# A change to a kernel

A Trainium2 kernel in Tile for eight cores. Each change is traced through the code before it is run; then its result is given, and at the end why.

## The inputs

From the reference program:

~~~python
kernel_name = 'mk_vit_tower_postln_d2_tok_img1024_r4_f86a9c'
~~~

The reference program's inputs, by name, type and shape, before any split over the cores:

~~~text
x: bfloat16 [32, 3, 96, 96]
L0_tok_W: bfloat16 [256, 768]
L0_tok_b: bfloat16 [256]
L0_tok_cls_token: bfloat16 [1, 1, 256]
L0_tok_pos_embedding: bfloat16 [1, 37, 256]
L0_attn_q_heads: bfloat16 [256, 256]
L0_attn_k_heads: bfloat16 [256, 256]
L0_attn_v_heads: bfloat16 [256, 256]
L0_attn_output_proj: bfloat16 [256, 256]
L0_ffn_Wr: bfloat16 [8, 256]
L0_ffn_We: bfloat16 [8, 256, 256]
L1_attn_w_q: bfloat16 [16, 64, 256]
L1_attn_w_k: bfloat16 [16, 64, 256]
L1_attn_w_v: bfloat16 [16, 64, 256]
L1_attn_w_o: bfloat16 [1024, 256]
L1_ffn_w_gate: bfloat16 [1024, 256]
L1_ffn_w_up: bfloat16 [1024, 256]
L1_ffn_w_down: bfloat16 [256, 1024]
~~~

## The kernel

This version passes the check below.

~~~python
import numpy as np
import ml_dtypes
from concourse import mybir
import concourse.bass as bass
BF = mybir.dt.bfloat16
F32 = mybir.dt.float32
F16 = mybir.dt.float16
ACT = mybir.ActivationFunctionType
ALU = mybir.AluOpType
AX = mybir.AxisListType.X
NEG = -1.0e30
T = 148
S = 37
def input_shard_spec():
    return {"x": (("core_a", "core_b", "hbm"), None, None, None)}
def _constants():
    c = np.zeros((128, 576), np.float32)
    c[:, 0:128] = np.eye(128)
    for i in range(2):
        c[0:S, 128 + 64 * i:128 + 64 * i + S] = np.eye(S)
    r = np.arange(S)
    for i in range(2):
        c[S, 128 + 64 * i + S:128 + 64 * i + 64] = 1.0
    c[S, 256:256 + S] = -1.0
    c[0:S, 256:256 + S] = np.where(r[None, :] <= r[:, None], 0.0, NEG)
    for b in range(4):
        c[0:S, 336 + S * b:336 + S * b + S] = np.eye(S)
        c[S, 336 + S * b] = 1.0
        c[S + 1, 336 + S * b + 1:336 + S * b + S] = 1.0
    t = np.arange(74)
    c[0:74, 488:488 + 74] = (t[:, None] < t[None, :]) & (t[:, None] // S == t[None, :] // S)
    return c.astype(ml_dtypes.bfloat16)
def _max_constants():
    c = np.zeros((128, 128 + S), np.float32)
    r = np.arange(S)
    spare = [64 * i + t for i in range(2) for t in range(S, 64)][:S]
    for i in range(2):
        c[64 * i:64 * i + S, 64 * i:64 * i + 64] = 1.0
        c[64 * i:64 * i + S, 128:128 + S] = np.eye(S)
        c[spare, 64 * i + r] = 1.0
    c[spare, 128:128 + S] = np.where(r[:, None] <= r[None, :], 0.0, NEG)
    return c.astype(ml_dtypes.bfloat16)
def kernel(tc, ins, outs):
    nc = tc.nc
    ins = {k: v[(slice(None),) * len(v.shape)] for k, v in ins.items()}
    out = outs[0][:, :, :].flatten_outer_dims()
    V, A, P, PE, SP = nc.vector, nc.scalar, nc.gpsimd, nc.tensor, nc.sync
    def bc(ap, shape):
        return ap.to_broadcast(shape)
    def view(ap, dims, off=0):
        return bass.AP(ap.tensor, ap.offset + off, [list(ap.ap[0])] + [list(d) for d in dims])
    ET = mybir.EngineType
    with tc.sbuf_pool(name="w", bufs=1) as wp, tc.sbuf_pool(name="a", bufs=1) as ap_, \
            tc.sbuf_pool(name="rot", bufs=2) as rp, tc.psum_pool(name="ps", bufs=1) as pp, \
            tc.manual_schedule(engines={ET.Pool, ET.PE, ET.DVE, ET.Activation}):
        def bk(i, dt=F32, name="bk"):
            return pp.tile([128, 512 if dt == F32 else 1024], dt, name=name, tag=f"b{i}")
        xn = wp.tile([72, 1536], BF, name="xn")
        SP.dma_start(out=xn[:], in_=ins["x"].rearrange("b c (h p) w -> (b c h) (p w)", p=16))
        cst = wp.tile([128, 576], BF, name="cst")
        A.dma_start(out=cst[:], in_=nc.inline_tensor(_constants(), name="kconst")[:, :])
        A.preload_act_table_set("natural_log_exp_and_others")
        def wT(name, key2d, rows, cols):
            t = wp.tile([128, cols // 128 * rows], BF, name=name)
            SP.dma_start_transpose(out=t[:].rearrange("p (a r) -> p a r", r=rows), in_=key2d)
            return t
        wtok = wT("wtok", ins["L0_tok_W"], 256, 768)
        add = wp.tile([39, 256], BF, name="add")
        A.dma_start(out=add[0:S, :], in_=ins["L0_tok_pos_embedding"][0, :, :])
        A.dma_start(out=add[S:S + 1, :], in_=ins["L0_tok_cls_token"][0, :, :])
        A.dma_start(out=add[S + 1:S + 2, :], in_=ins["L0_tok_b"].unsqueeze(0))
        wq0 = wT("wq0", ins["L0_attn_q_heads"], 256, 256)
        wk0 = wT("wk0", ins["L0_attn_k_heads"], 256, 256)
        cmx = wp.tile([128, 128 + S], BF, name="cmx")
        SP.dma_start(out=cmx[:], in_=nc.inline_tensor(_max_constants(), name="kmaxconst")[:, :])
        wv0 = wT("wv0", ins["L0_attn_v_heads"], 256, 256)
        wo0 = wT("wo0", ins["L0_attn_output_proj"], 256, 256)
        wr = wp.tile([8, 256], BF, name="wr")
        SP.dma_start(out=wr[:], in_=ins["L0_ffn_Wr"])
        ws = [wT("wg", ins["L1_ffn_w_gate"], 1024, 256), wT("wu", ins["L1_ffn_w_up"], 1024, 256)]
        we = wp.tile([128, 2, 8, 256], BF, name="we")
        for ic in range(2):
            SP.dma_start(out=we[:, ic], in_=ins["L0_ffn_We"][:, ic * 128:ic * 128 + 128, :].rearrange("e p f -> p e f"))
        wq1 = wT("wq1", ins["L1_attn_w_q"].rearrange("h d c -> (h d) c"), 1024, 256)
        wk1 = wT("wk1", ins["L1_attn_w_k"].rearrange("h d c -> (h d) c"), 1024, 256)
        ws.append(wT("wd", ins["L1_ffn_w_down"], 256, 1024))
        wv1 = wT("wv1", ins["L1_attn_w_v"].rearrange("h d c -> (h d) c"), 1024, 256)
        wo1 = wp.tile([128, 8, 256], BF, name="wo1")
        SP.dma_start(out=wo1[:], in_=ins["L1_attn_w_o"].rearrange("(a p) c -> p a c", p=128))
        ident = cst[:, 0:128]
        idp = cst[:, 128:256]
        maskq = cst[:, 256:256 + S]
        bones = cmx[:, 0:128]
        id2 = cmx[:, 128:128 + S]
        sel = cst[0:39, 336:336 + T]
        lt = cst[0:74, 488:562]
        pT = ap_.tile([128, 6, T], BF, name="pT")
        h0 = ap_.tile([128, 2, 4, 64], F16, name="h0")
        h2 = ap_.tile([128, 2, 4, 64], F16, name="h2")
        qT = ap_.tile([128, 4, 4, 64], F16, name="qT")
        kT = ap_.tile([128, 4, 4, 64], F16, name="kT")
        q1 = ap_.tile([128, 8, 4, 64], F16, name="q1")
        k1 = ap_.tile([128, 8, 4, 64], F16, name="k1")
        wq0p = wp.tile([128, 2, 16, 32], BF, name="wq0p")
        wk0p = wp.tile([128, 2, 16, 32], BF, name="wk0p")
        v0 = ap_.tile([128, 2, 16, 17], F16, name="v0")
        v1 = ap_.tile([128, 2, 16, 65], F16, name="v1")
        pt0 = ap_.tile([128, 32 * S + 32], F16, name="pt0")
        pt1 = ap_.tile([128, 2, 16 * S + 32], F16, name="pt1")
        eps = wp.tile([128, 1], F32, name="eps")
        id16 = wp.tile([128, 128], F16, name="id16")
        id32 = wp.tile([128, 128], F32, name="id32")
        ones32 = wp.tile([128, 128], F32, name="ones32")
        xr = wp.tile([72, 6, 16, 16], BF, name="xr")
        m1536 = wp.tile([128, 74], F16, name="m1536")
        id127 = wp.tile([128, 128], F32, name="id127")
        def pad(t):
            return t.rearrange("p a b t -> p (a b) t")[:, :, S:64]
        P.memset(wq0p[:].rearrange("p a h d -> p (a h) d")[:, :, 16:32], 0.0)
        P.memset(view(pT[:], [[T, 6], [S, 4]]), 0.0)
        P.memset(wk0p[:].rearrange("p a h d -> p (a h) d")[:, :, 16:32], 0.0)
        P.memset(pad(h0[:]), 0.0)
        P.memset(eps[:], 1e-5)
        P.tensor_copy(xr[:, 5], view(xn[:], [[96, 16], [1, 16]], 16 * 5))
        P.tensor_copy(id16[:], ident)
        P.memset(pad(qT[:]), 0.0)
        P.memset(pad(kT[:]), 0.0)
        P.memset(v0[:, :, :, 16:17], 1.0)
        P.memset(pt0[:, 32 * S:], 1.0)
        P.memset(pt1[:, :, 16 * S:], 1.0)
        P.memset(ones32[:], 1.0)
        P.tensor_copy(wk0p[:, :, :, 0:16].rearrange("p a h d -> p (a h) d"), wk0[:].rearrange("p (h d) -> p h d", d=16))
        P.memset(pad(h2[:]), 0.0)
        P.memset(v1[:, :, :, 64:65], 1.0)
        P.memset(pad(q1[:]), 0.0)
        P.memset(pad(k1[:]), 0.0)
        P.tensor_copy(id32[:], ident)
        P.memset(m1536[:], -1536.0)
        wz = wp.tile([128, 512], BF, name="wz")
        V.memset(wz[:], 0.0)
        def warm(b, n, cols=512):
            t = bk(b, name="warm")
            for _ in range(n):
                PE.matmul(t[:, 0:cols], wz[:, 0:128], wz[:, 0:cols], start=True, stop=True)
        warm(7, 6)
        V.tensor_copy(xr[:, 0:3], view(xn[:], [[16, 3], [96, 16], [1, 16]]))
        A.copy(xr[:, 3:5], view(xn[:], [[16, 2], [96, 16], [1, 16]], 48))
        pbs = []
        for half in range(2):
            pb = bk(half, BF, "pb")
            for wpi in range(6):
                PE.transpose(pb[:, wpi * 72:wpi * 72 + 72],
                             xr[:, wpi, half * 8:half * 8 + 8, :].rearrange("p a b -> p (a b)"), ident[0:72, 0:72])
            pbs.append(pb)
        def mask_mm(t, m, n8):
            PE.matmul(t[:, 0:n8 * S], idp, bc(m.unsqueeze(1), [128, n8, S]), start=True, stop=False)
        sb4 = [bk(4 + j, name="s0") for j in range(4)]
        for j in range(2):
            mask_mm(sb4[j], maskq, 8)
        for half in range(2):
            for c in range(3):
                src = view(pbs[half][:], [[18, 4], [1, 6], [72, 6]], c * 6)
                dst = view(pT[:], [[S, 4], [6, 6], [1, 6]], (c * 2 + half) * T + 1)
                if half == 0:
                    V.tensor_copy(dst, src)
                else:
                    A.copy(dst, src)
        V.tensor_copy(wq0p[:, :, :, 0:16].rearrange("p a h d -> p (a h) d"), wq0[:].rearrange("p (h d) -> p h d", d=16))
        hb_ = [bk(2 + ec, name="hps") for ec in range(2)]
        for ks in ((0, 2, 4), (1, 3, 5)):
            for ec in range(2):
                for k in ks:
                    PE.matmul(hb_[ec][:, 0:T], wtok[:, k * 256 + ec * 128:k * 256 + ec * 128 + 128], pT[:, k, :],
                              start=(k == 0), stop=False)
                if ks[0] == 1:
                    PE.matmul(hb_[ec][:, 0:T], add[:, ec * 128:ec * 128 + 128], sel, start=False, stop=True)
        V.tensor_copy(h0[:, 0, :, 0:S], hb_[0][:, 0:T].rearrange("p (b t) -> p b t", t=S))
        A.copy(h0[:, 1, :, 0:S], hb_[1][:, 0:T].rearrange("p (b t) -> p b t", t=S))
        z = [None, None]
        def ztok(p):
            z[p] = bk(0 if p == 0 else 6, name="z1")
            PE.matmul(z[p][0:74, 0:256], wz[:, 0:74], wz[:, 0:256], start=True, stop=False)
            for ic in range(2):
                PE.matmul(z[p][0:74, ic * 128:ic * 128 + 128], h0c[:, ic, p * 74:p * 74 + 74], id16[:], start=False, stop=False)
        for j in range(2, 4):
            mask_mm(sb4[j], maskq, 8)
        n = 0
        for gg in range(2):
            for w, dst in ((wq0p, qT), (wk0p, kT)):
                b_ = bk((1, 2, 3, 1)[n], name="qk")
                for g2 in range(2):
                    g = gg * 2 + g2
                    for ic in range(2):
                        PE.matmul(b_[:, g2 * T:g2 * T + T], w[:, ic, 4 * g:4 * g + 4, :].rearrange("p h d -> p (h d)"),
                                  h0[:, ic, :, 0:S], start=(ic == 0), stop=(ic == 1))
                d = dst[:, gg * 2:gg * 2 + 2, :, 0:S].rearrange("p a b t -> p (a b) t")
                sr = b_[:, 0:2 * T].rearrange("p (a t) -> p a t", t=S)
                if n % 2 == 0:
                    V.tensor_copy(d, sr)
                else:
                    A.copy(d, sr)
                n += 1
        negm = ap_.tile([128, 4, 8], BF, name="negm")
        a0 = ap_.tile([128, 2, 256], F16, name="a0")
        def heads0(banks, lw, rw, first, last):
            for p in range(2):
                for g in range(4):
                    for i in range(2):
                        for j in range(4):
                            PE.matmul(banks[j][64 * i:64 * i + 64, (p * 4 + g) * S:(p * 4 + g) * S + S],
                                      lw[32 * j:32 * j + 16, g, 2 * p + i, :], rw[32 * j:32 * j + 16, g, 2 * p + i, 0:S],
                                      start=(first and p == 0 and g == 0), stop=(last and p == 1 and g == 3))
        wsum = ap_.tile([128, 3, 4], F32, name="wsum")
        wabs = ap_.tile([128, 1024], BF, name="wabs")
        NS = (4, 4, 4)
        def abs_act(k, c):
            n = 2048 // NS[k]
            A.activation(wabs[:, 0:n], ws[k][:, c * n:c * n + n], ACT.Abs, accum_out=wsum[:, k, c:c + 1])
        dneg = ap_.tile([128, 4, 8, S], BF, name="dneg")
        def neg_max(nm, sb, dn, eng):
            V.tensor_reduce(out=nm, in_=sb[:, 0:8 * S].rearrange("p (h k) -> p h k", k=S),
                            axis=AX, op=ALU.max, negate=True)
            if eng is not None:
                diag(nm, dn, eng)
        def diag(nm, dn, eng):
            eng.tensor_tensor(out=dn, in0=bc(nm.unsqueeze(2), [128, 8, S]), in1=bc(id2.unsqueeze(1), [128, 8, S]),
                              op=ALU.mult)
        def values0(p, t):
            for ic in range(2):
                PE.matmul(t, h0[:, ic, 2 * p:2 * p + 2, :].rearrange("p a b -> p (a b)"),
                          wv0[:, ic * 256:ic * 256 + 256], start=(ic == 0), stop=(ic == 1))
        def v0_dst(p):
            return v0[:, p, :, 0:16]
        vb0 = bk(0, name="vb")
        values0(0, vb0[:, 0:256])
        A.copy(v0_dst(0), vb0[:, 0:256].rearrange("p (h d) -> p h d", d=16))
        h0c = ap_.tile([128, 2, T], F16, name="h0c")
        A.copy(h0c[:].rearrange("p a (b t) -> p (a b) t", t=S), h0[:].rearrange("p a b t -> p (a b) t")[:, :, 0:S])
        heads0(sb4, qT, kT, False, True)
        for j in range(4):
            neg_max(negm[:, j, :], sb4[j], dneg[:, j], P if j < 2 else None)
        for j in (2, 3):
            diag(negm[:, j, :], dneg[:, j], V)
        st4 = [bk(1 + j, name="st0") for j in range(4)]
        heads0(st4, kT, qT, True, False)
        def exp0(j):
            PE.matmul(st4[j][:, 0:8 * S], bones, dneg[:, j], start=False, stop=True)
            A.activation(pt0[:, j * 8 * S:(j + 1) * 8 * S], st4[j][:, 0:8 * S], ACT.Exp, scale=0.25)
        obs = [bk(7, name="o0"), None]
        def pv0(p, j):
            for g in range(4):
                h = 4 * g + j
                for i in range(2):
                    c0 = (j * 8 + p * 4 + g) * S
                    PE.matmul(obs[p][64 * i:64 * i + 64, h * 17:h * 17 + 17], pt0[64 * i:64 * i + S, c0:c0 + 64],
                              v0[64 * i:64 * i + S, p, h, :], start=True, stop=True)
        exp0(0)
        vb1 = bk(5, name="vb")
        values0(1, vb1[:, 0:256])
        V.tensor_copy(v0_dst(1), vb1[:, 0:256].rearrange("p (h d) -> p h d", d=16))
        ztok(0)
        for j in (2, 1, 3):
            exp0(j)
        pv0(0, 0)
        pv0(0, 2)
        pv0(0, 1)
        pv0(0, 3)
        abs_act(0, 0)
        abs_act(0, 1)
        rs0 = ap_.tile([128, 2, 16], F32, name="rs0")
        aT = ap_.tile([128, 2, T], F16, name="aT")
        obs[1] = bk(5, name="o0")
        for j in range(4):
            pv0(1, j)
        ztok(1)
        o3s = [obs[p][:, 0:272].rearrange("p (h d) -> p h d", d=17) for p in range(2)]
        for p in range(2):
            V.reciprocal(rs0[:, p, :], o3s[p][:, :, 16])
            V.tensor_tensor(out=a0[:, p, :].rearrange("p (h d) -> p h d", d=16), in0=o3s[p][:, :, 0:16],
                            in1=bc(rs0[:, p, :].unsqueeze(2), [128, 16, 16]), op=ALU.mult)
            tb = bk(2 + p, F16, "at")
            for ic in range(2):
                PE.transpose(tb[:, ic * 128:ic * 128 + 128], a0[:, p, ic * 128:ic * 128 + 128], id16[:])
            if p == 0:
                warm(4, 1)
            A.copy(view(aT[:], [[T, 2], [S, 2], [1, S]], p * 74), view(tb[:], [[128, 2], [64, 2], [1, S]]))
        wb_ = bk(1, BF, "wrb")
        for ic in range(2):
            PE.transpose(wb_[:, ic * 8:ic * 8 + 8], wr[:, ic * 128:ic * 128 + 128], ident[0:8, 0:8])
        abs_act(0, 2)
        for p in range(2):
            for ic in range(2):
                PE.matmul(z[p][0:74, 0:256], aT[:, ic, p * 74:p * 74 + 74], wo0[:, ic * 256:ic * 256 + 256],
                          start=False, stop=(ic == 1))
        ide5 = wp.tile([128, 128], F32, name="ide5")
        P.tensor_scalar(out=ide5[:], in0=ident, scalar1=1e-5, scalar2=0.0, op0=ALU.mult, op1=ALU.add)
        lneps = wp.tile([74, 1], F32, name="lneps")
        P.memset(lneps[:], float(np.log(1e-5)))
        P.tensor_scalar(out=id127[:], in0=ident, scalar1=127.0, scalar2=0.0, op0=ALU.mult, op1=ALU.add)
        wrT = ap_.tile([128, 2, 8], BF, name="wrT")
        V.tensor_copy(wrT[:].rearrange("p a e -> p (a e)"), wb_[:, 0:16])
        def ln_rstd(rs):
            A.activation(rs[:, 1:2], rs[:, 0:1], ACT.Exp, scale=-0.5)
        def ln_stats(zz, nm, fill=None, st6=None, rstd=True):
            mv = rp.tile([74, 2], F32, name=nm + "mv")
            rs = rp.tile([74, 2], F32, name=nm + "rs")
            if st6 is None:
                st6 = rp.tile([74, 6], F32, name=nm + "s")
                V.bn_stats(out=st6[:], in_=zz)
            if fill is not None:
                next(fill)
            V.bn_aggr(out=mv[:], in_=st6[:])
            A.activation(rs[:, 0:1], mv[:, 1:2], ACT.Ln, bias=eps[0:74, :])
            if rstd:
                ln_rstd(rs)
            return mv, rs
        def ln_apply(zz, dst, mr):
            V.tensor_scalar(out=dst, in0=zz, scalar1=mr[0][:, 0:1], scalar2=mr[1][:, 1:2],
                            op0=ALU.subtract, op1=ALU.mult)
        wmean = ap_.tile([128, 3], F32, name="wmean")
        winv = ap_.tile([128, 3], F32, name="winv")
        qw = [[wp.tile([128, 1024], BF, name=f"qw{k}{ic}") for ic in range(2)] for k in range(3)]
        def wmean_mm(k, b):
            mb = bk(b, name="wm")
            PE.matmul(mb[:, 0:NS[k]], ones32[:], wsum[:, k, 0:NS[k]], start=True, stop=True)
            return mb
        def wmean_of(k, mb):
            tot = rp.tile([128, 1], F32, name="wtot")
            V.tensor_reduce(out=tot[:], in_=mb[:, 0:NS[k]], axis=AX, op=ALU.add)
            yield
            V.tensor_scalar(out=wmean[:, k:k + 1], in0=tot[:], scalar1=1.0 / 262144.0, scalar2=1e-5,
                            op0=ALU.mult, op1=ALU.max)
            yield
            V.reciprocal(winv[:, k:k + 1], wmean[:, k:k + 1])
            yield
        def tern_a(k, ic, eng=P):
            eng.tensor_scalar(out=qw[k][ic][:], in0=ws[k][:, ic * 1024:ic * 1024 + 1024], scalar1=winv[:, k:k + 1],
                            scalar2=192.0, op0=ALU.mult, op1=ALU.add)
        def tern_b(k, ic):
            V.tensor_scalar(out=qw[k][ic][:], in0=qw[k][ic][:], scalar1=191.0, scalar2=193.0, op0=ALU.max, op1=ALU.min)
        def tern_c(k, ic):
            P.tensor_scalar(out=qw[k][ic][:], in0=qw[k][ic][:], scalar1=1.0, scalar2=-192.0, op0=ALU.mult, op1=ALU.add)
        h1b = ap_.tile([74, 2, 256], F16, name="h1b")
        h1T = ap_.tile([128, 2, T], F16, name="h1T")
        zz = [z[p][0:74, 0:256] for p in range(2)]
        ms = [ln_stats(zz[p], "ln1") for p in range(2)]
        for p in range(2):
            ln_apply(zz[p], h1b[:, p, :], ms[p])
        warm(2, 4)
        abs_act(0, 3)
        ye = [ap_.tile([74, 5, 256], F16, name=f"ye{p}") for p in range(2)]
        lbs, wks = [None, None], [None, None]
        ybs = {}
        def trans1(p):
            tb = bk(4 - p, F16, name="h1t")
            for ic in range(2):
                PE.transpose(tb[:, ic * 74:ic * 74 + 74], h1b[:, p, ic * 128:ic * 128 + 128], id16[0:74, 0:74])
            A.copy(h1T[:, :, p * 74:p * 74 + 74], tb[:, 0:148].rearrange("p (a t) -> p a t", a=2))
        def logits(p):
            lbs[p] = bk(7 if p == 0 else 5, name="lg")
            for ic in range(2):
                PE.matmul(lbs[p][0:74, 0:8], h1T[:, ic, p * 74:p * 74 + 74], wrT[:, ic, :], start=(ic == 0), stop=(ic == 1))
        def gate():
            G = [{}, {}]
            for p in range(2):
                G[p]["m8"] = rp.tile([74, 8], F32, name="m8")
                V.max(out=G[p]["m8"][:], in_=lbs[p][0:74, 0:8])
            for p in range(2):
                nv1 = rp.tile([74, 1], F32, name="nv1")
                V.tensor_scalar(out=nv1[:], in0=G[p]["m8"][:, 0:1], scalar1=-1.0, scalar2=None, op0=ALU.mult)
                mk = rp.tile([74, 8], BF, name="mk")
                V.tensor_scalar(out=mk[:], in0=lbs[p][0:74, 0:8], scalar1=G[p]["m8"][:, 1:2], scalar2=None, op0=ALU.is_ge)
                ex = rp.tile([74, 8], F32, name="ex")
                A.activation(ex[:], lbs[p][0:74, 0:8], ACT.Exp, bias=nv1[:])
                cm = bk(1 + p, name="cm")
                PE.matmul(cm[0:74, 0:8], lt, mk[:], start=True, stop=True)
                G[p].update(ex=ex, cm=cm)
            mb0 = G[1]["cm"][:, 16:20]
            PE.matmul(mb0, ones32[:], wsum[:, 0, :], start=True, stop=True)
            w0 = wmean_of(0, mb0)
            for p in range(2):
                we_ = rp.tile([74, 8], F32, name="we_")
                den = rp.tile([74, 1], F32, name="den")
                V.scalar_tensor_tensor(out=we_[:], in0=lbs[p][0:74, 0:8], scalar=G[p]["m8"][:, 1:2], in1=G[p]["ex"][:],
                                       op0=ALU.is_ge, op1=ALU.mult, accum_out=den[:])
                G[p].update(we=we_, den=den)
            next(w0)
            for p in range(2):
                rden = rp.tile([74, 1], F32, name="rden")
                V.reciprocal(rden[:], G[p]["den"][:])
                wk = rp.tile([74, 8], F32, name="wk")
                V.scalar_tensor_tensor(out=wk[:], in0=G[p]["cm"][0:74, 0:8], scalar=13.5, in1=G[p]["we"][:],
                                       op0=ALU.is_lt, op1=ALU.mult)
                G[p].update(rden=rden, wk=wk)
            next(w0)
            for p in range(2):
                wkn = rp.tile([74, 8], F32, name="wkn")
                V.tensor_scalar(out=wkn[:], in0=G[p]["wk"][:], scalar1=G[p]["rden"][:], scalar2=None, op0=ALU.mult)
                wks[p] = wkn
            next(w0)
            for ic in range(2):
                tern_a(0, ic)
        YB = (4, 3, 7, 5)
        def experts(p, t):
            yb = bk(YB[t], name="yb")
            for ic in range(2):
                PE.matmul(yb[0:74, :], h1T[:, ic, p * 74:p * 74 + 74],
                          we[:, ic, 2 * t:2 * t + 2, :].rearrange("p a f -> p (a f)"), start=(ic == 0), stop=(ic == 1))
            ybs[p, t] = yb
        def weigh_a(p, t):
            A.activation(ye[p][:, t, :], ybs[p, t][0:74, 0:256], ACT.Copy, scale=wks[p][:, 2 * t:2 * t + 1])
        def weigh_b(p, t, alone=False):
            w, y, src = wks[p][:, 2 * t + 1:2 * t + 2], ye[p][:, t, :], ybs[p, t][0:74, 256:512]
            if alone:
                V.tensor_scalar(out=ye[p][:, 4, :], in0=src, scalar1=w, scalar2=None, op0=ALU.mult)
            else:
                V.scalar_tensor_tensor(out=y, in0=src, scalar=w, in1=y, op0=ALU.mult, op1=ALU.add)
        z2 = [None, None]
        def comb(p, ts, last=True):
            for t in ts:
                PE.matmul(z2[p][0:74, 0:256], id16[0:74, 0:74], ye[p][:, t, :], start=False, stop=(t == ts[-1] and last))
        trans1(0)
        warm(2, 1)
        trans1(1)
        for p in range(2):
            z2[p] = bk(0 if p == 0 else 6, name="z2")
            PE.matmul(z2[p][0:74, 0:256], id16[0:74, 0:74], h1b[:, p, :], start=True, stop=False)
        logits(0)
        logits(1)
        abs_act(1, 0)
        experts(0, 0)
        gate()
        abs_act(1, 1)
        for t in range(1, 4):
            experts(0, t)
        weigh_b(0, 1, True)
        for t in (0, 2, 3, 1):
            weigh_a(0, t)
        for t in (0, 2, 3):
            weigh_b(0, t)
        YB = (1, 2, 4, 7)
        for t in range(4):
            experts(1, t)
        comb(0, (4, 0, 2, 1, 3))
        weigh_b(1, 0, True)
        for t in (1, 2, 3, 0):
            weigh_a(1, t)
        for t in (1, 2, 3):
            weigh_b(1, t)
        comb(1, (4, 1, 2, 0, 3))
        abs_act(1, 2)
        sb2 = [[bk(1 + 2 * p + r, name="s1") for r in range(2)] for p in range(2)]
        for p in range(2):
            for r in range(2):
                mask_mm(sb2[p][r], maskq, 8)
        h2b = ap_.tile([74, 2, 256], F16, name="h2b")
        zz = [z2[p][0:74, 0:256] for p in range(2)]
        ms = []
        for p in range(2):
            ms.append(ln_stats(zz[p], "ln2"))
        abs_act(1, 3)
        warm(5, 3)
        ln_apply(zz[0], h2b[:, 0, :], ms[0])
        ln_apply(zz[1], h2b[:, 1, :], ms[1])
        for ic in range(2):
            tern_b(0, ic)
            tern_c(0, ic)
        for p in range(2):
            if p == 1:
                warm(7, 1)
                mb1 = wmean_mm(1, 5)
            tb = bk(7 if p == 1 else 0, F16, "h2t")
            for ic in range(2):
                PE.transpose(tb[:, ic * 74:ic * 74 + 74], h2b[:, p, ic * 128:ic * 128 + 128], id16[0:74, 0:74])
            A.copy(h2[:, :, 2 * p:2 * p + 2, 0:S], tb[:, 0:148].rearrange("p (a i t) -> p a i t", a=2, i=2))
        for _ in wmean_of(1, mb1):
            pass
        for ic in range(2):
            tern_a(1, ic)
        warm(0, 1)
        abs_act(2, 0)
        abs_act(2, 1)
        n = 0
        for c0, cn in ((0, 3), (3, 3), (6, 2)):
            for w, dst in ((wq1, q1), (wk1, k1)):
                b_ = bk((0, 6, 5, 7, 0, 6)[n], name="qk1")
                for c in range(cn):
                    for ic in range(2):
                        PE.matmul(b_[:, c * T:c * T + T], w[:, ic * 1024 + (c0 + c) * 128:ic * 1024 + (c0 + c) * 128 + 128],
                                  h2[:, ic, :, 0:S], start=(ic == 0), stop=(ic == 1))
                d = dst[:, c0:c0 + cn, :, 0:S].rearrange("p a b t -> p (a b) t")
                sr = b_[:, 0:cn * T].rearrange("p (a t) -> p a t", t=S)
                if n % 2 == 0:
                    V.tensor_copy(d, sr)
                else:
                    A.copy(d, sr)
                n += 1
        dneg1 = ap_.tile([128, 2, 2, 8, S], BF, name="dneg1")
        negm1 = ap_.tile([128, 2, 2, 8], BF, name="negm1")
        a1 = ap_.tile([128, 2, 1024], F16, name="a1")
        rs1 = ap_.tile([128, 2, 16], F32, name="rs1")
        yT = ap_.tile([128, 8, T], F16, name="yT")
        def heads1(banks, p, lw, rw, first, last):
            for c in range(8):
                for i in range(2):
                    for r in range(2):
                        PE.matmul(banks[r][64 * i:64 * i + 64, c * S:c * S + S],
                                  lw[64 * r:64 * r + 64, c, 2 * p + i, :], rw[64 * r:64 * r + 64, c, 2 * p + i, 0:S],
                                  start=(first and c == 0), stop=(last and c == 7))
        def values(p, hh, b, eng):
            b_ = bk(b, name="v1b")
            for ic in range(2):
                PE.matmul(b_[:], h2[:, ic, 2 * p:2 * p + 2, :].rearrange("p a b -> p (a b)"),
                          wv1[:, ic * 1024 + hh * 512:ic * 1024 + hh * 512 + 512], start=(ic == 0), stop=(ic == 1))
            d, src = v1[:, p, hh * 8:hh * 8 + 8, 0:64], b_[:].rearrange("p (h d) -> p h d", d=64)
            if eng is V:
                V.tensor_copy(d, src)
            else:
                A.copy(d, src)
        st2 = [None, None]
        tern_b(1, 0)
        values(0, 0, 5, A)
        abs_act(2, 2)
        abs_act(2, 3)
        for p in range(2):
            heads1(sb2[p], p, q1, k1, False, True)
        neg_max(negm1[:, 0, 0, :], sb2[0][0], dneg1[:, 0, 0], P)
        neg_max(negm1[:, 0, 1, :], sb2[0][1], dneg1[:, 0, 1], None)
        neg_max(negm1[:, 1, 0, :], sb2[1][0], dneg1[:, 1, 0], P)
        diag(negm1[:, 0, 1, :], dneg1[:, 0, 1], V)
        neg_max(negm1[:, 1, 1, :], sb2[1][1], dneg1[:, 1, 1], None)
        diag(negm1[:, 1, 1, :], dneg1[:, 1, 1], V)
        tern_b(1, 1)
        for ic in range(2):
            tern_c(1, ic)
        for p in range(2):
            st2[p] = [bk(((0, 6), (5, 7))[p][r], name="st1") for r in range(2)]
            heads1(st2[p], p, k1, q1, True, False)
        def exps(p):
            for r in range(2):
                PE.matmul(st2[p][r][:, 0:8 * S], bones, dneg1[:, p, r], start=False, stop=True)
                A.activation(pt1[:, p, r * 8 * S:(r + 1) * 8 * S], st2[p][r][:, 0:8 * S], ACT.Exp, scale=0.125)
        values(0, 1, 1, A)
        exps(0)
        mb2 = wmean_mm(2, 2)
        for _ in wmean_of(2, mb2):
            pass
        for ic in range(2):
            tern_a(2, ic)
        values(1, 0, 3, V)
        exps(1)
        GR = ((0, 6), (6, 6), (12, 4))
        z3 = [None, None]
        obs = {}
        def pv(p, gi):
            h0_, hn = GR[gi]
            ob = bk(((0, 6, 2), (7, 1, 5))[p][gi], name="o1")
            for hh in range(hn):
                h = h0_ + hh
                for i in range(2):
                    c0 = ((h % 2) * 8 + h // 2) * S
                    PE.matmul(ob[64 * i:64 * i + 64, hh * 65:hh * 65 + 65], pt1[64 * i:64 * i + S, p, c0:c0 + 64],
                              v1[64 * i:64 * i + S, p, h, :], start=True, stop=True)
            obs[p, gi] = ob[:, 0:hn * 65].rearrange("p (h d) -> p h d", d=65)
        def rec(p, gi):
            h0_, hn = GR[gi]
            V.reciprocal(rs1[:, p, h0_:h0_ + hn], obs[p, gi][:, :, 64])
        def norm(p, gi):
            h0_, hn = GR[gi]
            V.tensor_tensor(out=a1[:, p, h0_ * 64:(h0_ + hn) * 64].rearrange("p (h d) -> p h d", d=64),
                            in0=obs[p, gi][:, :, 0:64],
                            in1=bc(rs1[:, p, h0_:h0_ + hn].unsqueeze(2), [128, hn, 64]), op=ALU.mult)
        yts = [None, None]
        def ytrans(p, gi, b=None, o=None):
            c0, cn = ((0, 3), (3, 3), (6, 2))[gi]
            if b is not None:
                yts[p] = bk(b, F16, "yt")
                o = 0
            else:
                o = c0
            for c in range(cn):
                PE.transpose(yts[p][:, (o + c) * 128:(o + c) * 128 + 128], a1[:, p, (c0 + c) * 128:(c0 + c) * 128 + 128], id16[:])
        def yevac(p, c0, cn, eng=None, o=0):
            (A.copy if eng is None else V.tensor_copy)(view(yT[:], [[T, cn], [S, 2], [1, S]], c0 * T + p * 74),
                                                       view(yts[p][:], [[128, cn], [64, 2], [1, S]], o * 128))
        def proj(p, cs, first=False, last=False):
            if first:
                z3[p] = bk(0 if p == 0 else 6, name="z3")
                PE.matmul(z3[p][0:74, 0:256], id16[0:74, 0:74], h2b[:, p, :], start=True, stop=False)
            for c in cs:
                PE.matmul(z3[p][0:74, 0:256], yT[:, c, p * 74:p * 74 + 74], wo1[:, c, :], start=False,
                          stop=(last and c == 5))
        def norm_act(p, gi, a=0, n=4):
            h0_, hn = GR[gi]
            for h in range(h0_ + a, h0_ + a + n):
                A.activation(a1[:, p, h * 64:h * 64 + 64], obs[p, gi][:, h - h0_, 0:64], ACT.Copy, scale=rs1[:, p, h:h + 1])
        values(1, 1, 4, A)
        for gi in (2, 0, 1):
            pv(0, gi)
        for gi in (2, 0, 1):
            pv(1, gi)
        rec(0, 2)
        norm_act(0, 2)
        rec(0, 0)
        rec(0, 1)
        norm(0, 0)
        rec(1, 2)
        norm(0, 1)
        ytrans(0, 2, 4)
        norm_act(1, 2, 0, 2)
        yevac(0, 6, 2)
        ytrans(0, 0, 3)
        ytrans(0, 1)
        norm_act(1, 2, 2, 2)
        yevac(0, 0, 3)
        yevac(0, 3, 3, o=3)
        proj(0, (6, 7), True)
        warm(2, 1)
        proj(0, (0, 1, 2))
        rec(1, 0)
        rec(1, 1)
        norm(1, 0)
        norm(1, 1)
        for ic in range(2):
            tern_b(2, ic)
            tern_c(2, ic)
        ytrans(1, 2, 4)
        yevac(1, 6, 2)
        ytrans(1, 0, 3, 0)
        yevac(1, 0, 3)
        proj(0, (3, 4, 5), last=True)
        ytrans(1, 1, 5, 0)
        yevac(1, 3, 3, V)
        proj(1, (6, 7, 0, 1, 2, 3, 4), True)
        proj(1, (5,), last=True)
        every = wp.tile([74, 2, 8, 256], BF, name="every")
        mine = wp.tile([74, 2, 256], BF, name="mine")
        dz = ap_.tile([74, 2, 256], F32, name="dz")
        h3 = ap_.tile([74, 2, 256], F32, name="h3")
        xqT = ap_.tile([128, 2, T], BF, name="xqT")
        c3s = ap_.tile([74, 2], F32, name="c3s")
        c3w = ap_.tile([74, 2], F32, name="c3w")
        wd127 = ap_.tile([128, 1], F32, name="wd127")
        P.tensor_scalar(out=wd127[:], in0=wmean[:, 2:3], scalar1=1.0 / 127.0, scalar2=0.0, op0=ALU.mult, op1=ALU.add)
        mg2u = ap_.tile([128, 1], F32, name="mg2u")
        P.tensor_tensor(out=mg2u[:], in0=wmean[:, 0:1], in1=wmean[:, 0:1], op=ALU.mult)
        P.tensor_tensor(out=mg2u[:], in0=mg2u[:], in1=wmean[:, 1:2], op=ALU.mult)
        dbs = [None, None]
        def offset(p):
            dbs[p] = bk((2, 5)[p], name="db")
            for c in range(8):
                PE.matmul(dbs[p][0:74, 0:256], m1536[:], qw[2][c // 4][:, c % 4 * 256:c % 4 * 256 + 256],
                          start=(c == 0), stop=False)
        st = [{}, {}]
        e3 = ap_.tile([74, 2], F32, name="e3")
        def V_bn(p):
            st6 = rp.tile([74, 6], F32, name="ln3s")
            V.bn_stats(out=st6[:], in_=z3[p][0:74, 0:256])
            return st6
        def q_a(p, st6=None, es=True, mid=None):
            mr = st[p]["mr"] = ln_stats(z3[p][0:74, 0:256], "ln3", st6=st6, rstd=False)
            if mid is not None:
                mid()
            q_es(p)
            if es:
                ln_rstd(mr[1])
        def q_es(p):
            mr = st[p]["mr"]
            es = st[p]["es"] = rp.tile([74, 1], F32, name="es")
            A.activation(es[:], mr[1][:, 0:1], ACT.Exp, scale=0.5, bias=lneps[:])
        def q_b(p):
            V.tensor_scalar(out=dz[:, p, :], in0=z3[p][0:74, 0:256], scalar1=st[p]["mr"][0][:, 0:1], scalar2=None,
                            op0=ALU.subtract)
        def q_c(p):
            am = rp.tile([74, 1], F32, name="am")
            V.tensor_reduce(out=am[:], in_=dz[:, p, :], axis=AX, op=ALU.max, apply_absolute_value=True)
            st[p]["am"] = am
        def q_d(p):
            rstd = st[p]["mr"][1][:, 1:2]
            ds = rp.tile([74, 1], F32, name="ds")
            V.tensor_scalar(out=ds[:], in0=st[p]["am"][:], scalar1=st[p]["es"][:], scalar2=1.0 / 127.0,
                            op0=ALU.max, op1=ALU.mult)
            st[p]["ds"] = ds
            isx = rp.tile([74, 1], F32, name="isx")
            P.tensor_tensor(out=isx[:], in0=ds[:], in1=rstd, op=ALU.mult)
            c3 = c3s[:, p:p + 1]
            P.tensor_tensor(out=c3, in0=isx[:], in1=isx[:], op=ALU.mult)
            P.tensor_tensor(out=c3, in0=c3, in1=isx[:], op=ALU.mult)
            P.tensor_tensor(out=c3, in0=c3, in1=mg2u[0:74, :], op=ALU.mult)
            P.tensor_tensor(out=c3w[:, p:p + 1], in0=c3, in1=wd127[0:74, :], op=ALU.mult)
            P.tensor_scalar(out=h3[:, p, :], in0=dz[:, p, :], scalar1=rstd, scalar2=0.0, op0=ALU.mult, op1=ALU.add)
        def q_e(p):
            sx = rp.tile([74, 1], F32, name="sx")
            V.reciprocal(sx[:], st[p]["ds"][:])
            st[p]["sx"] = sx
        def q_f(p):
            xq = rp.tile([74, 256], F16, name="xq")
            if p == 0:
                A.activation(xq[:], dz[:, p, :], ACT.Copy, scale=st[p]["sx"][:], bias=1536.0)
            else:
                V.tensor_scalar(out=xq[:], in0=dz[:, p, :], scalar1=st[p]["sx"][:], scalar2=1536.0, op0=ALU.mult, op1=ALU.add)
            tb = bk(3, F16, "xqt")
            for ic in range(2):
                PE.transpose(tb[:, ic * 74:ic * 74 + 74], xq[:, ic * 128:ic * 128 + 128], id16[0:74, 0:74])
            st[p]["tb"] = tb
        def q_g(p):
            src = st[p]["tb"][:, 0:148].rearrange("p (a t) -> p a t", a=2)
            if p == 0:
                A.activation(xqT[:, :, p * 74:p * 74 + 74], src, ACT.Copy, bias=-1536.0)
            else:
                V.tensor_scalar(out=xqT[:, :, p * 74:p * 74 + 74], in0=src, scalar1=-1536.0, scalar2=None, op0=ALU.add)
        hi = ap_.tile([128, 2, 8, 74], F32, name="hi")
        hm = ap_.tile([128, 2, 74], F32, name="hm")
        r2s, ubs = {}, {}
        def gu_mm(p, half, up):
            b_ = bk((((0, 1), (6, 0)), ((4, 7), (3, 4)))[up][p][half], name="ub" if up else "gb")
            for c in range(4):
                c_ = half * 4 + c
                for ic in range(2):
                    PE.matmul(b_[:, c * 74:c * 74 + 74], qw[up][ic][:, c_ * 128:c_ * 128 + 128],
                              xqT[:, ic, p * 74:p * 74 + 74], start=(ic == 0), stop=(ic == 1))
            if up:
                ubs[p, half] = b_
            else:
                r = r2s[p, half] = rp.tile([128, 296], F32, name=f"r{half}")
                A.activation(r[:], b_[:, 0:296], ACT.Relu)
        def square(p, half):
            r2 = rp.tile([128, 296], F32, name=f"q{half}")
            A.activation(r2[:], r2s[p, half][:], ACT.Square)
            r2s[p, half] = r2
        def hi_mul(p, half):
            V.tensor_tensor(out=hi[:, p, half * 4:half * 4 + 4, :].rearrange("p c t -> p (c t)"), in0=r2s[p, half][:],
                            in1=ubs[p, half][:, 0:296], op=ALU.mult)
        def hi_max(p):
            V.tensor_reduce(out=hm[:, p, :], in_=hi[:, p].rearrange("p c t -> p t c"), axis=AX, op=ALU.max,
                            apply_absolute_value=True)
        hq = ap_.tile([128, 2, 8, 74], F16, name="hq")
        hs = ap_.tile([128, 2, 8, 74], F32, name="hs")
        z4 = ap_.tile([74, 2, 256], F32, name="z4")
        hx = ap_.tile([74, 2], F32, name="hx")
        stp = ap_.tile([74, 2], F32, name="stp")
        hts, shs, bbs = [None, None], [None, None], [None, None]
        def hm_T(p):
            tb = hts[p] = bk((1, 6)[p], name="hmt")
            PE.matmul(tb[0:74, 128:129], ide5[0:74, 0:74], e3[:, p:p + 1], start=True, stop=True)
            PE.transpose(tb[0:74, 0:128], hm[:, p, :], id32[:])
        def h_scale(p):
            V.tensor_reduce(out=hx[:, p:p + 1], in_=hts[p][0:74, 0:129], axis=AX, op=ALU.max)
            sh = shs[p] = rp.tile([74, 1], F32, name="sh")
            V.reciprocal(sh[:], hx[:, p:p + 1])
            P.tensor_tensor(out=stp[:, p:p + 1], in0=hx[:, p:p + 1], in1=c3w[:, p:p + 1], op=ALU.mult)
        def h_bcast(p):
            bbs[p] = bk((7, 0)[p], name="shb")
            PE.matmul(bbs[p][:, 0:74], bc(shs[p][:], [74, 128]), id127[0:74, 0:74], start=True, stop=True)
        def h_quant(p, c0, cn, eng=V):
            b_ = bbs[p]
            if eng is P:
                b_ = rp.tile([128, 74], F32, name="shc")
                A.copy(b_[:], bbs2[:, 0:74])
            eng.tensor_tensor(out=hs[:, p, c0:c0 + cn, :], in0=hi[:, p, c0:c0 + cn, :],
                            in1=bc(b_[:, 0:74].unsqueeze(1), [128, cn, 74]), op=ALU.mult)
            if eng is V:
                hq_of(p, c0, cn)
        def hq_of(p, c0, cn):
            A.activation(hq[:, p, c0:c0 + cn, :], hs[:, p, c0:c0 + cn, :], ACT.Copy, bias=1536.0)
        def down(p, c0, cn):
            for c in range(c0, c0 + cn):
                PE.matmul(dbs[p][0:74, 0:256], hq[:, p, c, :], qw[2][c // 4][:, c % 4 * 256:c % 4 * 256 + 256],
                          start=False, stop=(c == 7))
        zz = [z4[:, p, :] for p in range(2)]
        def z4_of(p):
            V.scalar_tensor_tensor(out=zz[p], in0=dbs[p][0:74, 0:256], scalar=stp[:, p:p + 1], in1=h3[:, p, :],
                                   op0=ALU.mult, op1=ALU.add)
        q_a(0)
        q_b(0)
        q_c(0)
        offset(0)
        st6 = V_bn(1)
        q_d(0)
        q_a(1, st6, es=False, mid=lambda: (q_e(0), q_f(0)))
        q_b(1)
        q_g(0)
        ln_rstd(st[1]["mr"][1])
        for half in range(2):
            gu_mm(0, half, 0)
        q_c(1)
        q_d(1)
        q_e(1)
        q_f(1)
        for half in range(2):
            square(0, half)
        q_g(1)
        for half in range(2):
            gu_mm(0, half, 1)
        hi_mul(0, 0)
        V.reciprocal(e3[:], c3s[:])
        hi_mul(0, 1)
        for half in range(2):
            gu_mm(1, half, 0)
        for half in range(2):
            square(1, half)
            gu_mm(1, half, 1)
        hi_max(0)
        hi_mul(1, 0)
        offset(1)
        hm_T(0)
        hi_mul(1, 1)
        h_scale(0)
        warm(3, 2)
        hi_max(1)
        h_bcast(0)
        bbs2 = bk(1, name="shb2")
        PE.matmul(bbs2[:, 0:74], bc(shs[0][:], [74, 128]), id127[0:74, 0:74], start=True, stop=True)
        hm_T(1)
        warm(3, 2)
        h_quant(0, 4, 4, P)
        h_quant(0, 0, 4)
        hq_of(0, 4, 4)
        h_scale(1)
        h_bcast(1)
        down(0, 0, 8)
        for c0, cn in ((0, 2), (2, 3), (5, 3)):
            h_quant(1, c0, cn)
            down(1, c0, cn)
        z4_of(0)
        m0 = ln_stats(zz[0], "ln4")
        z4_of(1)
        m1 = ln_stats(zz[1], "ln4")
        ln_apply(zz[0], mine[:, 0, :], m0)
        ln_apply(zz[1], mine[:, 1, :], m1)
        ov = out.rearrange("(r p t) c -> p t r c", r=8, p=2)
        with tc.collective(replica_groups=[list(range(8))], shared_outs=[every[:]], sems=2) as cc:
            incs = [cc.remote_dma_broadcast_einops(every[:, p], mine[:, p], remote_sem=cc.sems[p],
                                                   repeat="R p f -> S p R f") for p in range(2)]
            for p in range(2):
                cc.wait_inc(cc.sems[p], incs[p], acquire=[every[:, p]])
                SP.dma_start(out=ov[p], in_=every[:, p])
~~~

## The check

Each version is built for the chip and then run in the instruction-level simulator with its race detector on. The run must end, and the outputs must be finite and agree with the reference within bounds. A version can fail by a data race, a semaphore race, a deadlock, NaN or inf, wrong values, a read of memory that it has not written, or a refusal by the build. The simulator fills memory that was never written with NaN and refuses most reads of bytes that still belong to an earlier tile. Tile gives a tile its slot at its first write; tiles of one tag take their slots in the order in which the code first writes them, while other ready work may be reordered; a deadlock over slots is found when the kernel is built.

## Change 1, to the kernel above

~~~diff
--- before.py
+++ after.py
@@ -242,7 +242,9 @@
         for j in (2, 3):
             diag(negm[:, j, :], dneg[:, j], V)
         st4 = [bk(1 + j, name="st0") for j in range(4)]
+        warm(0, 2)
         heads0(st4, kT, qT, True, False)
+        warm(0, 1)
         def exp0(j):
             PE.matmul(st4[j][:, 0:8 * S], bones, dneg[:, j], start=False, stop=True)
             A.activation(pt0[:, j * 8 * S:(j + 1) * 8 * S], st4[j][:, 0:8 * S], ACT.Exp, scale=0.25)
@@ -530,9 +532,6 @@
         diag(negm1[:, 0, 1, :], dneg1[:, 0, 1], V)
         neg_max(negm1[:, 1, 1, :], sb2[1][1], dneg1[:, 1, 1], None)
         diag(negm1[:, 1, 1, :], dneg1[:, 1, 1], V)
-        tern_b(1, 1)
-        for ic in range(2):
-            tern_c(1, ic)
         for p in range(2):
             st2[p] = [bk(((0, 6), (5, 7))[p][r], name="st1") for r in range(2)]
             heads1(st2[p], p, k1, q1, True, False)
@@ -542,11 +541,11 @@
                 A.activation(pt1[:, p, r * 8 * S:(r + 1) * 8 * S], st2[p][r][:, 0:8 * S], ACT.Exp, scale=0.125)
         values(0, 1, 1, A)
         exps(0)
-        mb2 = wmean_mm(2, 2)
-        for _ in wmean_of(2, mb2):
-            pass
+        w2 = wmean_of(2, wmean_mm(2, 2))
+        next(w2)
+        tern_b(1, 1)
         for ic in range(2):
-            tern_a(2, ic)
+            tern_c(1, ic)
         values(1, 0, 3, V)
         exps(1)
         GR = ((0, 6), (6, 6), (12, 4))
@@ -602,7 +601,11 @@
         rec(0, 2)
         norm_act(0, 2)
         rec(0, 0)
+        next(w2)
         rec(0, 1)
+        next(w2)
+        for ic in range(2):
+            tern_a(2, ic)
         norm(0, 0)
         rec(1, 2)
         norm(0, 1)
~~~

### Trace

1. The hunks, in order.
   - Hunk 1 adds `warm(0, 2)` before `heads0(st4, kT, qT, True, False)` and `warm(0, 1)` after it: two new "warm" tiles under tag b0, written by PE from `wz`.
   - Hunk 2 removes `tern_b(1, 1)` (DVE) and both `tern_c(1, ic)` (Pool) from before the `st2` heads; they touch `qw[1]`.
   - Hunk 3 replaces the exhausted loop over `wmean_of(2, mb2)` with `w2 = wmean_of(2, wmean_mm(2, 2))` and one `next(w2)`, puts `tern_b(1, 1)` and `tern_c(1, ic)` there, and drops `tern_a(2, ic)`. It touches tag b2, `wtot`, `qw[1]`.
   - Hunk 4 adds two `next(w2)` around `rec(0, 1)`, then `tern_a(2, ic)` on Pool. It touches `wmean`, `winv`, `qw[2]`.

2. Tag b0 around hunk 1. Does a live tile sit there? In order, b0 holds `pb` of half 0, then `vb0`, then the two new warm tiles, then `z[0]` from `ztok(0)`. `vb0` is read once, by `A.copy(v0_dst(0), vb0[:, 0:256]...)`, emitted before `heads0(sb4, ...)`. The first warm matmul therefore waits on that copy, and the copy waits only on `values0(0, ...)`, earlier on PE. No cycle is possible there.

3. What follows the warm tiles? `ztok(0)` runs after `exp0(0)` and `values0(1, ...)`, and opens with `PE.matmul(z[p][0:74, 0:256], wz..., start=True, stop=False)`. By the Trainium skill's PSUM page, a first_mm matmul clears the bits of its own bank over the written quadrants and overwrites, so warm data cannot enter z.

4. Can the warm matmuls break the open groups of `st4`? Those sit in banks 1 to 4, opened by `start=True` at p=0, g=0 and closed in `exp0`. The warm writes name bank 0 alone, and the same page limits the clear to the bank containing the output. `wz` was zeroed by `V.memset(wz[:], 0.0)` long before. Shape: 512 fp32 columns, exactly one bank.

5. How far does the generator get? `wmean_mm(2, 2)` is an argument, so its matmul is emitted at once, after `exps(0)`. First `next`: `tot` from `mb`. Second: `wmean[:, 2:3]`. Third: `V.reciprocal(winv[:, 2:3])`, then the last yield. Hunk 3 has one call and hunk 4 two: three in all. None exhausts the generator, so no StopIteration arises.

6. Is `winv[:, 2:3]` written before `tern_a(2, 0)` reads it? The third call precedes the loop in hunk 4, and both accesses are on tiles that are tracked across DVE and Pool. `wmean[:, 2:3]` is read next by `wd127`, far later.

7. Bank 2. Its earlier tenant is `sb2[0][1]` (1 + 0 + 1), last read by the `neg_max(negm1[:, 0, 1, :], ...)` that precedes. The next tenant is `pv(0, 2)`, bank `(0, 6, 2)[2]`. The only reader of `mb` is the reduce in the first `next`, emitted before `pv`; the postponed steps read `tot` in SBUF. So PE's wait for b2 is met by a DVE instruction that does not follow it. Had the reduce been postponed too, DVE's `rec(0, 2)` would sit ahead of it; it was not. `wtot` has two slots and three tiles; the tile for k=0 was finished in `gate()`.

8. `qw[1]`, half by half. `tern_a(1, 0)` and `(1, 1)` on Pool, `tern_b(1, 0)` before the `values(0, 0, 5, A)` call, `tern_b(1, 1)` in its new place, then `tern_c(1, 0)`, `(1, 1)`. Each half still runs a, b, c once. The reader is `gu_mm(p, half, 1)`, long after.

9. Do DVE and Pool wait on each other in a ring? DVE at `tern_b(1, 1)` needs Pool's `tern_a(1, 1)`, emitted before the dneg1 diags. Pool at `tern_c(1, 1)` needs DVE's `tern_b(1, 1)`. Pool at `tern_a(2, 0)` needs DVE's third step; DVE needs it back only at `tern_b(2, 0)`, after `norm(1, 1)`. All edges point backward in emission order. DVE's first `next` waits for PE's mean matmul, which waits for ACT's `abs_act(2, 3)`, also earlier.

10. `qw[2]`: a in hunk 4, then the unchanged `tern_b(2, ic)`, `tern_c(2, ic)`, then `offset(0)`. The order holds. The name `mb2` has no other use. No operand form is new, and Pool still touches only SBUF.

11. Weighing. The riskiest new access is the read of `winv[:, 2:3]` by the moved `tern_a(2, ic)`; the second `next(w2)` of hunk 4 closes it. Next is the new b0 tenancy, closed by `A.copy(v0_dst(0), ...)`. The arithmetic is unchanged, and a pass is forecast.

Verdict before the run: it passes the check (chance of passing: 95 in 100).

### Result

The version passed the check.

## Why change 1 passed

A near version deadlocked:

~~~text
concourse.bass_interp.DeadlockException: Deadlock detected!
Tile o1_974 (needed by I-975, InstMatmult from kernel.py::560) is waiting for a slot of tag 'b2' of pool 'ps' (bufs=1); all of that tag's slots are held by wm_960.
If the tiles on a line above must be live at the same time, raise bufs= for their tag or give some of them another tag.
Core 0, ins I-976, InstMatmult from kernel.py::560 deadlocked waiting for instruction I-975, InstMatmult from kernel.py::560 to start in instruction I-976
Core 0, ins I-977, InstMatmult from kernel.py::560 deadlocked waiting for instruction I-976, InstMatmult from kernel.py::560 to start in instruction I-977
[cut]
~~~

From that version to this one:

~~~diff
--- before.py
+++ after.py
@@ -533,7 +533,4 @@
         neg_max(negm1[:, 1, 1, :], sb2[1][1], dneg1[:, 1, 1], None)
         diag(negm1[:, 1, 1, :], dneg1[:, 1, 1], V)
-        tern_b(1, 1)
-        for ic in range(2):
-            tern_c(1, ic)
         for p in range(2):
             st2[p] = [bk(((0, 6), (5, 7))[p][r], name="st1") for r in range(2)]
@@ -546,4 +543,8 @@
         exps(0)
         w2 = wmean_of(2, wmean_mm(2, 2))
+        next(w2)
+        tern_b(1, 1)
+        for ic in range(2):
+            tern_c(1, ic)
         values(1, 0, 3, V)
         exps(1)
@@ -600,5 +601,4 @@
         rec(0, 2)
         norm_act(0, 2)
-        next(w2)
         rec(0, 0)
         next(w2)
~~~

The tightest place is tag b2. `wmean_mm(2, 2)` puts the mean there, and its only reader is the `V.tensor_reduce` in the first step of `wmean_of`. The tag has one slot, and its next tenant is `pv(0, 2)`, since `(0, 6, 2)[2]` is 2 and `pv` runs gi 2 first.

The passing version emits `next(w2)` directly after `w2 = wmean_of(2, wmean_mm(2, 2))`. The reduce thus stands on DVE ahead of `rec(0, 2)` and frees b2 before `pv` needs it. The two later steps use only `tot`, `wmean` and `winv` in SBUF, so postponing them holds no bank.

The near version ran its first `next(w2)` after `rec(0, 2)` and `norm_act(0, 2)`. `rec(0, 2)` reads the output of `pv(0, 2)`, which waits for b2. b2 is held until the reduce, and the reduce stands behind `rec(0, 2)` on DVE. The message names `o1_974` waiting for tag 'b2' held by `wm_960`. It prints no DVE instruction (the trace is cut), so that half of the ring comes from the code and is likely.

The rule comes from the message and the code: with bufs=1, and on an engine whose order `manual_schedule` fixes, the last read of the old tile may not follow, on its engine, an instruction that needs the new tile. The kernel before the change exhausted the generator before `pv`.

On a chip. No chip run of this version is shown, and a pass in the simulator leaves that open.

The trace in hindsight. The forecast was right, and by the right cause. Step 7 decided it: the only reader of `mb` is emitted before `pv`, and the step names the order that would fail, with `rec(0, 2)` ahead of the reduce, which is the near version's fault. Step 5's count holds: one `next` in hunk 3 and two in hunk 4 make three, for three yields. The banks hold as well: `sb2[0][1]` is 1 + 0 + 1 = 2, and `wtot` has three tiles on two slots. The pass settles, for the simulator, the doubts about the new b0 tenancy in step 2, the Pool and DVE ring in step 9 and the moved read of `winv[:, 2:3]` in step 6.

To carry over. When a generator or helper that reads a PSUM tile with bufs=1 is split and its steps are spread over the schedule, on an engine whose order `manual_schedule` fixes, check that the step with the tile's last read stays, on its engine, ahead of every instruction that waits for the next tile of that tag. Later steps that touch only SBUF may move as far as their own readers and the slots of the SBUF tiles that they read allow.
